# A change to a kernel

A Trainium2 kernel in raw Bass. Each change is traced through the code before it is run; then its result is given, and at the end why.

## The inputs

From the reference program:

~~~python
kernel_name = 'mk_hybrid_d1_jaxref_r8_90fca9'
~~~

The reference program's inputs, by name, type and shape:

~~~text
L0_attn_a_x: float32 [4, 1024, 128]
L0_attn_a_omega_proj_w: float32 [2016, 128]
L0_attn_a_omega_proj_b: float32 [2016]
L0_attn_a_omega_out_w: float32 [128, 64]
L0_attn_a_omega_out_b: float32 [128]
L0_attn_a_vq_proj_in_w: float32 [64, 128]
L0_attn_a_vq_proj_in_b: float32 [64]
L0_attn_a_vq_proj_out_w: float32 [128, 64]
L0_attn_a_vq_proj_out_b: float32 [128]
L0_attn_a_codebook: float32 [32, 64]
L0_attn_a_omega_mix: float32 []
L0_attn_a_vq_mix: float32 []
L0_attn_a_norm_w: float32 [128]
L0_attn_b_Wq: float32 [16, 8, 128]
L0_attn_b_bq: float32 [16, 8]
L0_attn_b_Wk: float32 [16, 8, 128]
L0_attn_b_bk: float32 [16, 8]
L0_attn_b_Wv: float32 [16, 8, 128]
L0_attn_b_bv: float32 [16, 8]
L0_attn_b_Wo: float32 [128, 128]
L0_attn_b_bo: float32 [128]
L0_ffn_router_w: float32 [8, 128]
L0_ffn_w1: float32 [8, 128, 256]
L0_ffn_w2: float32 [8, 256, 128]
~~~

## The kernel

This version passes the check below. Parts that the changes do not touch are left out, as marked.

~~~python
from contextlib import ExitStack
import concourse.bass as bass
from concourse import mybir
ALU = mybir.AluOpType
ACT = mybir.ActivationFunctionType
AX = mybir.AxisListType
F32 = mybir.dt.float32
F32R = mybir.dt.float32r
I32 = mybir.dt.int32
U32 = mybir.dt.uint32
P = 128
B, L, D = 4, 1024, 128
TPB = L // P
BLK = 512
NBLK = B * L // BLK
TPK = BLK // P
LNA = 4
RMA = 2
OD = 64
VD, VC = 64, 32
E, HID = 8, 256
CH = HID // P
H, DH = 16, 8
HG = 4
NG = H // HG
RB = 32
STEPS = 2 * TPB
BSTEPS = NG * STEPS
LN_EPS, RMS_EPS, NORM_EPS = 1e-5, 1e-6, 1e-12
RSQRT_MAGIC = 1597463007.0
OMEGA_HALF = OD * OD // 2
C_ID, C_NMQ, C_NMK, C_IOTA, C_ONE, C_END = 0, 128, 129, 130, 162, 163
def ds(start, n):
    return bass.ds(start, n)
class Chain:
    def __init__(self, eng, sem):
        self.eng, self.sem, self.n, self.base = eng, sem, 0, 0
    def __call__(self, ins):
        self.n += 1
        ins.then_inc(self.sem, 1)
        self.eng.wait_ge(self.sem, self.base + self.n)
    def enter(self, rounds_done, per_round):
        self.base, self.n0 = rounds_done * per_round, self.n
    def leave(self, rounds, per_round):
        assert self.n - self.n0 == per_round, (self.n - self.n0, per_round)
        self.base, self.n = 0, self.n0 + rounds * per_round
FFN_CHAIN = 23
ATT_CHAIN = 44
def hybrid_layer(nc, a, out):
    ctx = ExitStack()
    with ctx:
        def sb(name, shape, dt=F32):
            return ctx.enter_context(nc.sbuf_tensor(name, shape, dt))
        def ps(name, shape, dt=F32):
            return ctx.enter_context(nc.psum_tensor(name, shape, dt))
        def sem(name):
            return ctx.enter_context(nc.semaphore(name))
# ... lines 58 to 62 left out
        w2s = sb("w2s", [P, E * CH, D])
        Km = sb("Km", [P, NG, HG, L], F32R)
        Q = sb("Q", [P, NG, L], F32R)
        PB = sb("PB", [P, 2, HG, BLK])
        SC = sb("SC", [P, 4096])
        VH = sb("VH", [P, 2048])
        Vg = sb("Vg", [P, 2, TPB, HG, RB])
        Kst = sb("Kst", [P, BLK], F32R)
        tr = sb("tr", [P, BLK], F32R)
# ... lines 72 to 91 left out
        one = cst[:, C_ONE:C_END].rearrange("p (a b c) -> p a b c", a=1, b=1)
        relu_b, sq_b = PB[:, 0], PB[:, 1]
        hTa = PB[:].rearrange("p a j n -> p (a j n)")
        w_om = SC[:]
        ob = SC[:, 0:1024].rearrange("p (t c) -> p t c", c=P)
        oT2 = SC[:, 1024:2048]
        MX = SC[:, 2048:2560].rearrange("p (t c) -> p t c", c=P)
# ... lines 99 to 103 left out
        hbA = w2f.rearrange("p (r t d) -> p r t d", r=LNA, d=D)
        par_buf = (VH[:], w2f)
        Vst = VH[:, 0:1024]
        hf = VH[:, 1024:2048].rearrange("p (u n) -> p u n", u=2)
        w1f = VH[:]
        wqf = Vg[:].rearrange("p a t j r -> p (a t j r)")[:, 0:2 * NG * P]
        st = sb("st", [P, LNA * TPK, 6])
        mv = sb("mv", [P, LNA * TPK, 2])
        ve = sb("ve", [P, LNA * TPK])
        rs = sb("rs", [P, LNA * TPK])
        nt = sb("nt", [P, LNA * TPK])
        ssq = sb("ssq", [P, NBLK * TPK])
        hsum = sb("hsum", [P, NBLK])
        hm = sb("hm", [P, B])
        lgT = sb("lgT", [E, BLK])
        lg = sb("lg", [P, TPK, E])
        m8 = sb("m8", [P, TPK, 8])
        ix = sb("ix", [P, TPK, 8], U32)
        ixf = sb("ixf", [P, TPK, 2])
        dd = sb("dd", [P, TPK])
        ed = sb("ed", [P, TPK])
        eds = sb("eds", [P, TPK])
        pr = sb("pr", [P, 2, TPK])
        wa = sb("wa", [P, TPK, E])
        wb = sb("wb", [P, TPK, E])
        mxp = sb("mxp", [P, TPB, HG])
        rc = sb("rc", [P, TPK, HG])
        vgf = Vg[:].rearrange("p a t j r -> p (a t j r)")
        Ub = vgf[0:OD, 1024:1280].rearrange("p (b j) -> p b j", b=B)
        Nn = SC[0:OD, 1024:1280].rearrange("p (b j) -> p b j", b=B)
        Wout = vgf[0:OD, 1280:1408]
        Wouth = vgf[0:OD, 1408:1536]
        Mg = SC[:, 1536:2048].rearrange("p (b d) -> p b d", b=B)
        wpi = vgf[:, 1536:1600]
        wpo = vgf[0:VD, 1600:1728]
        code = vgf[0:VC, 1728:1792]
        coden = vgf[0:VC, 1792:1856]
        bpb = vgf[0:B, 1856:1920]
        crow = SC[:, 2048:2560].rearrange("p (b d) -> p b d", b=B)
        row = lgT[0:1, :].rearrange("p (k d) -> p k d", k=4)
        cbrow = vgf[0:1, 1920:2048]
        bpc = sb("bpc", [VD, 1])
        v4 = sb("v4", [B, VD])
        v4n = sb("v4n", [B, VD])
        vT = sb("vT", [VD, B])
        vqT = sb("vqT", [VD, B])
        vnT = sb("vnT", [VD, B])
        cnT = sb("cnT", [VD, VC])
        ssn = sb("ssn", [VC, 2])
        rsn = sb("rsn", [VC, 2])
        ntn = sb("ntn", [VC, 2])
        sc4 = sb("sc4", [B, VC])
        m84 = sb("m84", [B, 8])
        ix4 = sb("ix4", [B, 8], U32)
        if4 = sb("if4", [B, 1])
        oh = sb("oh", [B, VC])
        ohT = sb("ohT", [VC, B])
        pad = sb("pad", [1, 1])
        bvc = sb("bvc", [P, 1])
        mix = small[:, 0:1]
        vqm = small[:, 1:2]
        six = ps("six", [P, 6, BLK])
        big, s1 = six[:, 0:4], six[:, 4:6]
        se = six[:, 0:2]
        sm = six[:, 2:6].rearrange("p (r a) n -> p r (a n)", a=2)
        acc = ps("acc", [P, BLK])
        misc = ps("misc", [P, BLK])
        S = {n: sem(n) for n in (
            "x0_loaded", "x1_loaded", "x2_loaded", "x3_loaded", "cst_loaded", "w1_loaded", "w2_loaded",
            "wom_loaded", "vq_loaded", "attw_loaded", "wqk_loaded", "ub_loaded", "bu0_loaded", "bu1_loaded",
            "dve_step", "h_ready", "lnt_done", "ht_ready", "hlo_ready",
            "w1_split", "rw_split", "wqk_split", "km_zeroed", "pool_zeroed", "fills_done",
            "hm_ready", "vqp_done", "par_done", "par_taken", "ubt_done", "nn_ready", "om_done", "om_taken",
            "cn_ready", "cnt_done", "cnt_taken", "vsc_done", "oh_ready", "oht_done", "oht_taken", "code_done",
            "vq_ready", "crow_done", "crow_ready", "mg_ready", "cb_ready", "cbr_done", "cbr_taken", "cbb_done",
            "cbb_ready", "a2_done", "a2_sq", "t_ready", "x1_ready",
            "router_done", "lgt_stored", "lg_done", "lg_taken", "d_ready", "ed_ready",
            "hid_done", "relu_done", "sqv_done", "sqa_done", "y_done", "comb_done",
            "s2_done", "s1_done", "pv_done", "exp_done", "max_done", "acc_stored",
            "qkp_done", "qkp_taken", "qk_split", "km_stored", "mx_ready", "mxt_done", "q_shifted",
            "ot_done", "o_normed", "obt_done", "obt_stored", "wo_done", "x_added", "x_biased",
            "v_done", "v_stored", "vg_ready", "out_stored", "mx_zeroed")}
        G_ = S.__getitem__
        x_loaded = [G_(f"x{b}_loaded") for b in range(B)]
        block = ctx.enter_context(nc.Block())
        def ln_count(kind, n):
            return NBLK * kind + n + 1
        def bank_a1(n):
            return misc[:] if n % 2 == 0 else acc[:]
        @block.sync
        def _(sp):
            xv = a["x"].rearrange("b (p i) d -> p b (i d)", p=P)
            for b in range(B):
                sp.dma_start(x[:, b * L:(b + 1) * L], xv[:, b, :]).then_inc(x_loaded[b], 16)
                if b == 0:
                    sp.dma_start(cst[:], a["cst"]).then_inc(G_("cst_loaded"), 16)
            sp.dma_start(w1f.rearrange("p (e h) -> p e h", e=E),
                         a["w1"].rearrange("e d h -> d e h")).then_inc(G_("w1_loaded"), 16)
            sp.dma_start(w_om, a["w_om"]).then_inc(G_("wom_loaded"), 16)
            for dst, src in ((Wout, a["woutT"]), (wpi, a["wpiT"]), (wpo, a["wpoT"]), (code, a["cb"]),
                             (row[0:1, 0, :], a["bpo"]), (row[0:1, 1, :], a["bout"]), (row[0:1, 2, :], a["bo"]),
                             (bpc[:], a["bpi"].rearrange("a n -> n a")), (bpb, a["bpi"].broadcast_to([B, VD])),
                             (mix, a["mix"].broadcast_to([P, 1])), (vqm, a["vqm"].broadcast_to([P, 1])),
                             (nwb[:], a["nw"].broadcast_to([P, D])), (bvc[:], a["bv"].rearrange("a n -> n a"))):
                sp.dma_start(dst, src).then_inc(G_("vq_loaded"), 16)
            for dst, src in ((wqf[:, 0:NG * P], a["wqs"]), (wqf[:, NG * P:2 * NG * P], a["wks"]),
                             (rwf[:], a["rwT"])):
                sp.dma_start(dst, src).then_inc(G_("wqk_loaded"), 16)
            for dst, src in ((wvT[:], a["wvT"]), (woT[:], a["woT"]), (bqk[:, 0:NG], a["bqs"]),
                             (bqk[:, NG:2 * NG], a["bks"])):
                sp.dma_start(dst, src).then_inc(G_("attw_loaded"), 16)
            for hv in range(2):
                if hv == 0:
                    sp.wait_ge(G_("w1_split"), 2)
                else:
                    sp.wait_ge(G_("lnt_done"), NBLK)
                sp.dma_start(par_buf[hv][32:32 + B, :], a["b_om"][:, hv * OMEGA_HALF:(hv + 1) * OMEGA_HALF]
                             .broadcast_to([B, OMEGA_HALF])).then_inc(G_(f"bu{hv}_loaded"), 16)
            for hv in range(2):
                sp.wait_ge(G_("par_taken"), 4 * (hv + 1))
                for b in range(B):
                    sp.dma_start(Ub[hv * 32:(hv + 1) * 32, b, :],
                                 par_buf[hv][b:b + 1, :].rearrange("o (i j) -> o i j", j=OD)
                                 ).then_inc(G_("ub_loaded"), 16)
            sp.wait_ge(G_("ub_loaded"), 32 * B)
            sp.dma_start(w2s[:], a["w2"].rearrange("e (c h) d -> h (e c) d", c=CH)).then_inc(G_("w2_loaded"), 16)
            def spread_keys(done, g):
                for half in range(2):
                    sp.wait_ge(G_("qk_split"), 4 * done + 2 * half + 1)
                    for j in range(HG):
                        sp.dma_start(Km[RB * j:RB * (j + 1), g, j, half * BLK:(half + 1) * BLK].bitcast(F32),
                                     Kst[RB * j:RB * (j + 1), :].bitcast(F32)).then_inc(G_("km_stored"), 16)
            sp.wait_ge(G_("km_zeroed"), 1)
# ... lines 237 to 251 left out
        def _(pl):
# ... lines 253 to 262 left out
            for g in range(NG):
                ins = pl.memset(Km[:, g].bitcast(F32), 0.0)
            ins.then_inc(G_("km_zeroed"), 1)
            def residual_add(n):
                pl.wait_ge(G_("t_ready"), n + 1)
                pl.tensor_tensor(x[:, n * BLK:(n + 1) * BLK], x[:, n * BLK:(n + 1) * BLK], tA[:, n % 2, :],
                                 ALU.add).then_inc(G_("x1_ready"), 1)
            def low_part(kind, n):
                m = NBLK * (kind - 1) + n + 1
                pl.wait_ge(G_("ht_ready"), ln_count(kind, n))
                pl.tensor_tensor(hTl[:, ds((n % 4) * BLK, BLK)], hf_block(n), hTh[:, ds((n % 4) * BLK, BLK)]
                                 .bitcast(F32), ALU.subtract).then_inc(G_("hlo_ready"), 1)
                return m
            def hf_block(n):
                return VH[:, ds(1024 + (n % 2) * BLK, BLK)]
# ... lines 278 to 294 left out
            def bias_block(n):
                pl.wait_ge(G_("h_ready"), ln_count(2, n))
                xb = x[:, ds(n * BLK, BLK)].rearrange("p (t c) -> p t c", c=D)
                pl.tensor_tensor(xb, xb, cbb[:].rearrange("p (o c) -> p o c", o=1).broadcast_to([P, TPK, D]),
                                 ALU.add).then_inc(G_("x_biased"), 1)
            def group_values(g):
                v = Vst.rearrange("p (t h d) -> p t h d", t=TPB, d=DH)[:, :, HG * g:HG * (g + 1), :]
                pl.tensor_tensor(Vg[:, g % 2, :, :, 0:DH], v, one.broadcast_to([P, TPB, HG, DH]), ALU.mult).then_inc(G_("vg_ready"), 1)
            low_part(2, 0)
            low_part(2, 1)
# ... lines 305 to 309 left out
            bias_block(1)
            def attention_batch(b, last):
                group_values(1)
                if not last:
                    for u in range(2):
                        low_part(2, 2 * b + 2 + u)
                        bias_block(2 * b + 2 + u)
                for g in (2, 3):
                    pl.wait_ge(G_("pv_done"), BSTEPS * b + STEPS * (g - 1))
                    group_values(g)
                if not last:
                    pl.wait_ge(G_("v_stored"), 2 * b + 4)
                    pl.wait_ge(G_("pv_done"), BSTEPS * b + STEPS * 3)
                    group_values(0)
                if not last:
                    pl.wait_ge(G_("pv_done"), BSTEPS * b + BSTEPS)
            with pl.Fori(0, B - 1) as b:
                attention_batch(b, False)
# ... lines 328 to 332 left out
        def _(act):
            def ht_out(kind, n, guard=None):
                act.wait_ge(G_("lnt_done"), ln_count(kind, n))
                if guard is not None:
                    act.wait_ge(*guard)
                act.activation(VH[:, ds(1024 + (n % 2) * BLK, BLK)], misc[:], ACT.Copy)
                act.activation(hTh[:, ds((n % 4) * BLK, BLK)], misc[:], ACT.Copy).then_inc(G_("ht_ready"), 1)
# ... lines 340 to 354 left out
            def lo_free(kind, n):
                return G_("hlo_ready"), NBLK * (kind - 1) + n - 1
            def experts_block(f, n, last, beside=None):
                N = NBLK * f + n
                act.wait_ge(G_("router_done"), N + 1)
                act.activation(lgT[:], s1[0:E, 0, :], ACT.Copy).then_inc(G_("lgt_stored"), 1)
                for e in range(E):
# ... lines 362 to 364 left out
                        if c == 0 and not (f == 0 and n_is(n, 0) and e < 2):
                            act.wait_ge(G_("sqv_done"), E * N + e - 1)
                        act.activation(relu_b[:, q % 4, :], big[:, q % 2, :], ACT.Relu
                                       ).then_inc(G_("relu_done"), 1)
                    act.wait_ge(G_("relu_done"), CH * E * N + CH * e + 2)
                    if not (f == 0 and n_is(n, 0) and e < 2):
                        act.wait_ge(G_("y_done"), E * N + e - 1)
                    act.activation(sq_b[:, 2 * (e % 2) + 1, :], relu_b[:, (CH * e + 1) % 4, :], ACT.Square
                                   ).then_inc(G_("sqa_done"), 1)
                    if e == 1:
                        act.wait_ge(G_("d_ready"), N + 1)
                        act.activation(ed[:], dd[:], ACT.Exp).then_inc(G_("ed_ready"), 1)
                    if e == 6 and not last:
                        ht_out(2 * f + 1, n + 1, lo_free(2 * f + 1, n + 1))
                    if beside:
                        beside(e)
            def n_is(n, v):
                return isinstance(n, int) and n == v
            def experts(f):
                experts_block(f, 0, False, attention_end if f else None)
                with act.Fori(1, NBLK - 1) as n:
                    experts_block(f, n, False)
                experts_block(f, NBLK - 1, True, None if f else attention_start)
            def attention_start(e):
                if e == 0:
                    act.wait_ge(G_("attw_loaded"), 64)
                    act.activation(bqs, bqk[:, 0:NG], ACT.Copy, scale=DH ** -0.5).then_inc(G_("cb_ready"), 1)
                    act.wait_ge(G_("cb_ready"), 1)
                elif e in (1, 5):
                    ht_out(2, e // 5)
                elif e in (3, 4, 7):
                    proj_out(0, {3: 0, 4: 1, 7: 2}[e], 0)
            def attention_end(e):
                if e in (2, 3):
                    output_rows(B - 1, e - 2)
            def proj_out(count, task, g):
                act.wait_ge(G_("qkp_done"), count + task + 1)
                if not (isinstance(count, int) and count + task < 1):
                    act.wait_ge(G_("qk_split"), count + task)
                bias = bqs[:, g:g + 1] if task % 2 else bqk[:, NG + g:NG + g + 1]
                scale = DH ** -0.5 if task % 2 else 1.0
                act.activation(qf[:, task % 2, :], misc[:], ACT.Identity, bias=bias, scale=scale)
                act.activation(tr[:], misc[:], ACT.Identity, bias=bias, scale=scale
                               ).then_inc(G_("qkp_taken"), 1)
            def v_out(count, r):
                act.wait_ge(G_("v_done"), count + r + 1)
                act.activation(Vst[:, r * BLK:(r + 1) * BLK], misc[:], ACT.Copy).then_inc(G_("v_stored"), 1)
            bqs = small[:, 8:8 + NG]
            experts(0)
            proj_out(0, 3, 0)
            for r in range(2):
                v_out(0, r)
            for t in range(4):
                proj_out(4, t, 1)
            def output_rows(b, r):
                act.wait_ge(G_("obt_done"), 2 * b + r + 1)
                act.activation(oT2[:, r * BLK:(r + 1) * BLK], misc[:], ACT.Copy).then_inc(G_("obt_stored"), 1)
            def attention_batch(b, first, last):
                for k in range(BSTEPS):
                    g, kk = divmod(k, STEPS)
                    for j in range(HG):
                        act.wait_ge(G_("s2_done"), HG * (BSTEPS * b + k) + j + 1)
                        if j == 0 and not (first and k < 2):
                            act.wait_ge(G_("pv_done"), BSTEPS * b + k - 1)
                        act.activation(PB[:, k % 2, j, :], se[:, j % 2, :], ACT.Exp).then_inc(G_("exp_done"), 1)
                    if kk in (0, 8) and k > 0:
                        acc_out(b, k // 8 - 1, first)
                    if k == 0 and not first:
                        acc_out(b - 1, 7)
                    if k in (3, 8) and not first:
                        output_rows(b - 1, k // 8)
                    if kk in (4, 5, 6, 7) and not (last and g >= 2):
                        proj_out(4 * (4 * b + g + 2), kk - 4, (g + 2) % NG)
                    if not last and g == 3 and kk in (9, 10):
                        if kk == 9:
                            act.wait_ge(G_("vg_ready"), 4 * b + 4)
                        v_out(2 * b + 2, kk - 9)
                    if not last and g in (0, 1) and kk == 14:
                        ht_out(2, 2 * b + 2 + g, (G_("hlo_ready"), NBLK + 2 * b + 1 + g))
                    if last and g == 3 and kk == 9:
                        ht_out(3, 0, (G_("v_done"), 2 * B))
            def acc_out(b, i, first=False):
                act.wait_ge(G_("pv_done"), BSTEPS * b + 8 * (i + 1))
                if not (first and i == 0):
                    act.wait_ge(G_("ot_done"), 8 * b + i)
                act.activation(accS, acc[:], ACT.Copy).then_inc(G_("acc_stored"), 1)
            attention_batch(0, True, False)
            with act.Fori(1, B - 1) as b:
                attention_batch(b, False, False)
            attention_batch(B - 1, False, True)
            acc_out(B - 1, 7)
            experts(1)
        @block.vector
        def _(dve):
            link = Chain(dve, G_("dve_step"))
            def rsqrt(v, y, t):
                yi = y.bitcast(I32)
                link(dve.tensor_scalar(yi, v.bitcast(I32), 1, None, ALU.arith_shift_right))
                link(dve.tensor_scalar(yi, yi, -1.0, RSQRT_MAGIC, ALU.mult, ALU.add))
                for _ in range(3):
                    link(dve.tensor_tensor(t, y, y, ALU.mult))
                    link(dve.scalar_tensor_tensor(out=t, in0=t, scalar=-0.5, in1=v, op0=ALU.mult, op1=ALU.mult))
                    link(dve.scalar_tensor_tensor(out=y, in0=t, scalar=1.5, in1=y, op0=ALU.add, op1=ALU.mult))
            def ln_stats(n, tiles=TPK):
                for i in range(tiles):
                    ins = dve.bn_stats(st[:, i, :], x[:, ds(n * BLK + i * D, D)])
                link(ins)
                dve.memset(pad[:], 0.0)
                for i in range(tiles):
                    ins = dve.bn_aggr(mv[:, i, :], st[:, i, :])
                link(ins)
                link(dve.tensor_scalar(ve[:, 0:tiles], mv[:, 0:tiles, 1], LN_EPS, None, ALU.add))
            def ln_rsqrt(tiles=TPK):
                rsqrt(ve[:, 0:tiles], rs[:, 0:tiles], nt[:, 0:tiles])
            def ln_apply(n, dst, k):
                for i in range(TPK):
                    c = k * TPK + i
                    ins = dve.tensor_scalar(dst[:, i, :], x[:, ds(n * BLK + i * D, D)], mv[:, c, 0:1],
                                            rs[:, c:c + 1], ALU.subtract, ALU.mult)
                ins.then_inc(G_("h_ready"), 1)
            def ln_norm(kind, n):
                if not (kind == 1 and n_is(n, 0)):
                    dve.wait_ge(G_("lnt_done"), ln_count(kind, n) - 1)
                ln_apply(n, hb, 0)
            def layer_norm(kind, n):
                ln_stats(n)
                ln_rsqrt()
                ln_norm(kind, n)
            def n_is(n, v):
                return isinstance(n, int) and n == v
            def over_b(ap):
                return ap.broadcast_to([ap.shape[0], B, D])
# ... lines 497 to 522 left out
            def omega_params(c):
                dve.wait_ge(G_(f"bu{c // 4}_loaded"), 16)
                dve.wait_ge(G_("par_done"), c + 1)
                buf, cols = par_buf[c // 4], slice((c % 4) * BLK, (c % 4 + 1) * BLK)
                dve.tensor_tensor(buf[0:B, cols], big[0:B, c % 4, :], buf[32:32 + B, cols], ALU.add
                                  ).then_inc(G_("par_taken"), 1)
# ... lines 529 to 568 left out
            for s in range(3):
# ... lines 570 to 572 left out
                if s == 0:
                    dve.scalar_tensor_tensor(out=y, in0=z, scalar=1.0 / 6.0, in1=over_b(Wouth.rearrange(
                        "p (o d) -> p o d", o=1)), op0=ALU.mult, op1=ALU.add).then_inc(G_("om_taken"), 1)
                elif s == 1:
                    dve.tensor_tensor(y, z, over_b(Wout.rearrange("p (o d) -> p o d", o=1)), ALU.add
                                      ).then_inc(G_("om_taken"), 1)
                else:
                    link(dve.tensor_tensor(y, z, over_b(Wout.rearrange("p (o d) -> p o d", o=1)), ALU.add))
            dve.scalar_tensor_tensor(out=Mg[0:OD], in0=Mg[0:OD], scalar=mix[0:OD, :], in1=over_b(idb[0:OD]),
# ... lines 582 to 600 left out
            def add_expert(f, n, e):
                N = NBLK * f + n
                dve.wait_ge(G_("y_done"), E * N + e + 1)
                if not (f == 0 and n_is(n, 0) and e == 0):
                    dve.wait_ge(G_("comb_done"), E * N + e)
                for i in range(TPK):
                    xt = x[:, ds(n * BLK + i * D, D)]
                    ins = dve.scalar_tensor_tensor(out=xt, in0=big[:, 2 + e % 2, i * D:(i + 1) * D],
                                                   scalar=wexp[:, i * E + e:i * E + e + 1], in1=xt,
                                                   op0=ALU.mult, op1=ALU.add)
                ins.then_inc(G_("comb_done"), 1)
# ... lines 612 to 627 left out
                link(dve.tensor_scalar(eds[:], ed[:], 1.0, None, ALU.add))
                link(dve.reciprocal(pr[:, 0, :], eds[:]))
                link(dve.tensor_tensor(pr[:, 1, :], ed[:], pr[:, 0, :], ALU.mult))
                io = iota[:, 0:E].rearrange("p (o e) -> p o e", o=1).broadcast_to([P, TPK, E])
                for s, w in enumerate((wa, wb)):
                    ins = dve.tensor_tensor(w[:], io, ixf[:, :, s:s + 1].broadcast_to([P, TPK, E]), ALU.is_equal)
                link(ins)
                for s, w in enumerate((wa, wb)):
                    ins = dve.tensor_tensor(w[:], w[:], pr[:, s, :].rearrange("p (t o) -> p t o", o=1)
                                            .broadcast_to([P, TPK, E]), ALU.mult)
                link(ins)
                link(dve.tensor_tensor(wexp[:], wa[:].rearrange("p t e -> p (t e)"),
                                       wb[:].rearrange("p t e -> p (t e)"), ALU.add))
            def experts_block(f, n, last, beside=None):
                N = NBLK * f + n
                for e in range(E):
                    dve.wait_ge(G_("relu_done"), CH * E * N + CH * e + 1)
                    if not (f == 0 and n_is(n, 0) and e < 2):
                        dve.wait_ge(G_("y_done"), E * N + e - 1)
                    rl = relu_b[:, (CH * e) % 4, :]
                    dve.tensor_tensor(sq_b[:, 2 * (e % 2), :], rl, rl, ALU.mult).then_inc(G_("sqv_done"), 1)
                    if e == 0 and not n_is(n, 0):
                        add_expert(f, n - 1, E - 1)
                    if e == 1:
                        top_two(N)
                        expert_weights(N)
                    if e == 2:
                        add_expert(f, n, 0)
                    if e >= 2:
                        add_expert(f, n, e - 1)
                    if not last and e == 3:
                        if f == 0:
                            dve.wait_ge(G_("x1_ready"), NBLK)
                        ln_stats(n + 1)
                    if not last and e == 4:
                        ln_rsqrt()
                    if not last and e == 5:
                        ln_norm(2 * f + 1, n + 1)
                    if beside:
                        beside(e)
            def experts(f):
                experts_block(f, 0, False, attention_end if f else None)
                with dve.Fori(1, NBLK - 1) as n:
                    link.enter(n - 1, FFN_CHAIN)
                    experts_block(f, n, False)
                    link.leave(NBLK - 2, FFN_CHAIN)
                experts_block(f, NBLK - 1, True, None if f else attention_start)
                add_expert(f, NBLK - 1, E - 1)
            def attention_start(e):
                if e == 0:
                    layer_norm(2, 0)
                elif e == 2:
                    ln_stats(1)
                elif e == 3:
                    ln_rsqrt()
                    ln_norm(2, 1)
                    split_out(0, 0, 0)
                elif e == 4:
                    split_out(0, 1, 0)
                elif e == 7:
                    split_out(0, 2, 0)
            def attention_end(e):
                if e == 0:
                    normalise(B - 1, 7)
                elif e in (4, 5):
                    add_output(B - 1, e - 4)
            def split_out(count, task, g):
                dve.wait_ge(G_("qkp_taken"), count + task + 1)
                u = task // 2
                if task % 2:
                    dst, mask = Q[:, g, u * BLK:(u + 1) * BLK], nmq
                else:
                    dst, mask = Kst[:], nmk
                    if not (isinstance(count, int) and count + task == 0):
                        dve.wait_ge(G_("km_stored"), count * 32 + u * 64)
                dve.scalar_tensor_tensor(out=dst, in0=tr[:].bitcast(F32), scalar=mask, in1=qf[:, task % 2, :],
                                         op0=ALU.mult, op1=ALU.add).then_inc(G_("qk_split"), 1)
            def maxima(count, kk):
                for i in range(2):
                    t, j = kk // 2, 2 * (kk % 2) + i
                    dve.wait_ge(G_("s1_done"), count + 2 * kk + i + 1)
                    dve.reduce_max(mxp[:, t, j:j + 1], sm[:, i, :], AX.X).then_inc(G_("max_done"), 1)
            def minus_max(count, half):
                dve.wait_ge(G_("max_done"), count + STEPS * (half + 1))
                mh = MX.rearrange("p t (j r) -> p t j r", r=RB)
                mq = mxp[:, TPK * half:TPK * (half + 1)]
                link(dve.tensor_scalar(mh[:, :, :, 24].bitcast(F32R), mq, -1.0, None, ALU.mult))
                dve.scalar_tensor_tensor(out=mh[:, :, :, 25], in0=mq, scalar=-1.0, in1=mh[:, :, :, 24],
                                         op0=ALU.mult, op1=ALU.subtract).then_inc(G_("mx_ready"), 1)
            def shift_queries(count, g, half):
                dve.wait_ge(G_("mxt_done"), count + half + 1)
                qh = Q[:, g, half * BLK:(half + 1) * BLK]
                dve.tensor_tensor(qh, misc[:], qh.bitcast(F32), ALU.add).then_inc(G_("q_shifted"), 1)
            def normalise(b, i):
                g, u = i // 2, i % 2
                dve.wait_ge(G_("ot_done"), 8 * b + i + 1)
                o4 = misc[:].rearrange("p (t j r) -> p t j r", t=TPK, r=RB)
                link(dve.reciprocal(rc[:], o4[:, :, :, DH]))
                dst = ob[:, TPK * u:TPK * (u + 1), HG * DH * g:HG * DH * (g + 1)]
                dve.tensor_tensor(dst.rearrange("p t (j d) -> p t j d", d=DH), o4[:, :, :, 0:DH],
                                  rc[:].rearrange("p t (j o) -> p t j o", o=1).broadcast_to([P, TPK, HG, DH]),
                                  ALU.mult).then_inc(G_("o_normed"), 1)
            experts(0)
            dve.wait_ge(G_("mx_zeroed"), 1)
            split_out(0, 3, 0)
            for kk in range(STEPS):
                maxima(0, kk)
                if kk in (2, 4, 6, 8):
                    split_out(4, kk // 2 - 1, 1)
                if kk == 7:
                    minus_max(0, 0)
                if kk == 10:
                    shift_queries(0, 0, 0)
            minus_max(0, 1)
            def add_output(b, r):
                dve.wait_ge(G_("wo_done"), 2 * b + r + 1)
                dve.wait_ge(G_("x_biased"), 2 * b + r + 1)
                xb = x[:, ds(b * L + r * BLK, BLK)]
                dve.tensor_tensor(xb, misc[:], xb, ALU.add).then_inc(G_("x_added"), 1)
            def attention_batch(b, first, last):
                for k in range(BSTEPS):
                    g, kk = divmod(k, STEPS)
                    more = not (last and g == 3)
                    nxt = 4 * b + g + 1
                    if k == 1 and not first:
                        normalise(b - 1, 7)
                    if kk == 2:
                        shift_queries(2 * (4 * b + g), g, 1)
                    if kk == 3 and g > 0:
                        normalise(b, 2 * g - 1)
                    if k in (9, 10) and not first:
                        add_output(b - 1, k - 9)
                    if kk == 11 and more:
                        shift_queries(2 * nxt, (g + 1) % NG, 0)
                    if kk == 12:
                        normalise(b, 2 * g)
                    if more:
                        maxima(2 * STEPS * nxt, kk)
                    if kk in (4, 5, 6, 7) and not (last and g >= 2):
                        split_out(4 * (4 * b + g + 2), kk - 4, (g + 2) % NG)
                    if kk == 8 and more:
                        minus_max(2 * STEPS * nxt, 0)
                    if kk == 15 and more:
                        minus_max(2 * STEPS * nxt, 1)
                    if not last and g in (0, 1):
                        n = 2 * b + 2 + g
                        if kk == 8:
# ... lines 775 to 777 left out
                        if kk == 12:
                            ln_norm(2, n)
                    if last and g == 3 and kk == 4:
                        layer_norm(3, 0)
            attention_batch(0, True, False)
# ... lines 783 to 789 left out
        def _(pe):
            def ln_transpose(kind, n):
                pe.wait_ge(G_("h_ready"), ln_count(kind, n))
                for i in range(TPK):
                    ins = pe.transpose(misc[:, i * P:(i + 1) * P], hb[:, i, :], ident)
                ins.then_inc(G_("lnt_done"), 1)
# ... lines 796 to 815 left out
            def omega_params(c):
                if c >= 4:
                    pe.wait_ge(G_("par_taken"), c - 3)
                pe.matmul(big[0:B, c % 4, :], hm[:], w_om[:, c * BLK:(c + 1) * BLK], start=True, stop=True
                          ).then_inc(G_("par_done"), 1)
# ... lines 821 to 845 left out
            for s in range(3):
                if s:
                    pe.wait_ge(G_("om_taken"), s)
                for b in range(B):
                    ins = pe.matmul(acc[0:OD, b * D:(b + 1) * D], Nn[:, b, :], Wout if s == 0 else Mg[0:OD, b, :],
                                    start=True, stop=True)
                ins.then_inc(G_("om_done"), 1)
            pe.wait_ge(G_("crow_ready"), 1)
            pe.wait_ge(G_("mg_ready"), 1)
            for n in range(NBLK):
                if n >= 4:
                    pe.wait_ge(G_("t_ready"), n - 3)
                for i in range(TPK):
                    T = n * TPK + i
# ... lines 860 to 866 left out
            def n_is(n, v):
                return isinstance(n, int) and n == v
            def three(dst, wh, wl, hoff, width=BLK):
                hh, hl = hTh[:, ds(hoff, width)], hTl[:, ds(hoff, width)]
                pe.matmul(dst, wh, hh, start=True, stop=False)
                pe.matmul(dst, wl, hh, start=False, stop=False)
                return pe.matmul(dst, wh, hl, start=False, stop=True)
            def expert_out(N, e):
                pe.wait_ge(G_("sqv_done"), E * N + e + 1)
                pe.wait_ge(G_("sqa_done"), E * N + e + 1)
                if not (n_is(N, 0) and e < 2):
                    pe.wait_ge(G_("comb_done"), E * N + e - 1)
                for i in range(TPK):
                    for c in range(CH):
                        ins = pe.matmul(big[:, 2 + e % 2, i * D:(i + 1) * D],
                                        sq_b[:, 2 * (e % 2) + c, i * P:(i + 1) * P], w2s[:, CH * e + c, :],
                                        start=(c == 0), stop=(c == CH - 1))
                ins.then_inc(G_("y_done"), 1)
            def experts_block(f, n, last, beside=None):
                N = NBLK * f + n
# ... lines 887 to 889 left out
                for e in range(E):
# ... lines 891 to 907 left out
                    if e > 0:
                        expert_out(N, e - 1)
                    if e == 6 and not last:
                        pe.wait_ge(G_("ht_ready"), ln_count(2 * f + 1, n))
                        ln_transpose(2 * f + 1, n + 1)
                    if beside:
                        beside(e)
            def experts(f):
                if f == 0:
                    pe.wait_ge(G_("rw_split"), 2)
                    pe.wait_ge(G_("w1_split"), 2)
                    pe.wait_ge(G_("w2_loaded"), 16)
                experts_block(f, 0, False, attention_end if f else None)
                with pe.Fori(1, NBLK - 1) as n:
                    experts_block(f, n, False)
                experts_block(f, NBLK - 1, True, None if f else attention_start)
                expert_out(NBLK * f + NBLK - 1, E - 1)
            def attention_start(e):
                if e == 0:
                    pe.wait_ge(G_("wqk_split"), 4)
                    ln_transpose(2, 0)
                elif e == 2:
                    pe.wait_ge(G_("hlo_ready"), NBLK + 1)
                    project(0, 0, 0, 0)
                elif e == 3:
                    pe.wait_ge(G_("qkp_taken"), 1)
                    project(0, 1, 0, 0)
                elif e == 4:
                    pe.wait_ge(G_("qkp_taken"), 2)
                    ln_transpose(2, 1)
                elif e == 6:
                    pe.wait_ge(G_("hlo_ready"), NBLK + 2)
                    project(0, 2, 0, 0)
                elif e == 7:
                    pe.wait_ge(G_("qkp_taken"), 3)
                    project(0, 3, 0, 0)
            def attention_end(e):
                if e == 0:
                    turn_output(B - 1, 7)
                elif e == 1:
                    pe.wait_ge(G_("o_normed"), 8 * B)
                    output_transpose(B - 1, 0)
                elif e == 2:
                    pe.wait_ge(G_("obt_stored"), 2 * B - 1)
                    output_transpose(B - 1, 1)
                elif e == 3:
                    output_times_wo(B - 1, 0)
                elif e == 4:
                    pe.wait_ge(G_("x_added"), 2 * B - 1)
                    output_times_wo(B - 1, 1)
                elif e == 5:
                    pe.wait_ge(G_("x_added"), 2 * B)
            def project(count, task, g, b):
                wh, wl = ((wkh, wkl), (wqh, wql))[task % 2]
                three(misc[:], wh[:, g, :], wl[:, g, :], (b % 2) * 2 * BLK + (task // 2) * BLK
                      ).then_inc(G_("qkp_done"), 1)
            def values(r):
                for i in range(TPK):
                    ins = pe.matmul(misc[:, i * P:(i + 1) * P], hf[:, r, i * P:(i + 1) * P], wvT[:],
                                    start=True, stop=True)
                ins.then_inc(G_("v_done"), 1)
            def first_pass(count, g, kk, i):
                t, j = kk // 2, 2 * (kk % 2) + i
                if not (isinstance(count, int) and count == 0 and kk == 0):
                    pe.wait_ge(G_("max_done"), count + 2 * kk + i - 1)
                for th in range(2):
                    ins = pe.matmul(sm[:, i, th * BLK:(th + 1) * BLK], Q[:, g, t * P:(t + 1) * P],
                                    Km[:, g, j, th * BLK:(th + 1) * BLK], start=True, stop=True)
                ins.then_inc(G_("s1_done"), 1)
            def turn_maxima(count, half):
                pe.wait_ge(G_("mx_ready"), count + half + 1)
                for i in range(TPK):
                    ins = pe.transpose(misc[:, i * P:(i + 1) * P], MX[:, i, :], ident)
                ins.then_inc(G_("mxt_done"), 1)
            def turn_output(b, i):
                pe.wait_ge(G_("acc_stored"), 8 * b + i + 1)
                for t in range(TPK):
                    ins = pe.transpose(misc[:, t * P:(t + 1) * P], accS[:, t * P:(t + 1) * P], ident)
                ins.then_inc(G_("ot_done"), 1)
            def group_ready(done, g):
                pe.wait_ge(G_("qk_split"), 4 * done + 4)
                pe.wait_ge(G_("km_stored"), 128 * done + 128)
            experts(0)
            pe.wait_ge(G_("comb_done"), E * NBLK)
            pe.wait_ge(G_("qkp_taken"), 4)
            values(0)
            group_ready(0, 0)
            for kk in range(STEPS):
                if kk == 0:
                    pe.wait_ge(G_("v_stored"), 1)
                    values(1)
                elif kk == 1:
                    pe.wait_ge(G_("v_stored"), 2)
                    project(4, 0, 1, 0)
                elif kk in (3, 5, 7):
                    pe.wait_ge(G_("qkp_taken"), 4 + kk // 2)
                    project(4, kk // 2, 1, 0)
                elif kk == 10:
                    pe.wait_ge(G_("qkp_taken"), 8)
                    turn_maxima(0, 0)
                for i in range(2):
                    first_pass(0, 0, kk, i)
            pe.wait_ge(G_("q_shifted"), 1)
            def output_transpose(b, r):
                for t in range(TPK):
                    ins = pe.transpose(misc[:, t * P:(t + 1) * P], ob[:, TPK * r + t, :], ident)
                ins.then_inc(G_("obt_done"), 1)
            def output_times_wo(b, r):
                if r == 0:
                    pe.wait_ge(G_("obt_stored"), 2 * b + 2)
                for t in range(TPK):
                    c = (TPK * r + t) * P
                    ins = pe.matmul(misc[:, t * P:(t + 1) * P], oT2[:, c:c + P], woT[:], start=True, stop=True)
                ins.then_inc(G_("wo_done"), 1)
            def attention_batch(b, first, last):
                prev = None if first else (G_("o_normed"), 8 * b - 1)
                for k in range(BSTEPS):
                    g, kk = divmod(k, STEPS)
                    Gn = 4 * b + g
                    more = not (last and g == 3)
                    u, t = divmod(kk, TPB)
                    def second_pass(j):
                        if not (first and k == 0 and j < 2):
                            pe.wait_ge(G_("exp_done"), HG * (BSTEPS * b + k) + j - 1)
                        pe.matmul(se[:, j % 2, :], Km[:, g, j, t * P:(t + 1) * P],
                                  Q[:, g, u * BLK:(u + 1) * BLK], start=True, stop=True
                                  ).then_inc(G_("s2_done"), 1)
                    if kk == 0:
                        pe.wait_ge(G_("q_shifted"), 2 * Gn + 1)
                        if more:
                            group_ready(Gn + 1, (g + 1) % NG)
                    if kk == 8:
                        pe.wait_ge(G_("q_shifted"), 2 * Gn + 2)
                    second_pass(0)
                    second_pass(1)
                    if k > 0:
                        times_values(b, k - 1, first)
                    elif not first:
                        times_values(b - 1, BSTEPS - 1)
                    second_pass(2)
                    second_pass(3)
                    task = None
                    if kk == 2:
                        task = (turn_maxima, (2 * Gn, 1), "q_shifted", 2 * Gn + 2)
                    if kk == 3 and g > 0:
                        task = (turn_output, (b, 2 * g - 1), "o_normed", 8 * b + 2 * g)
                    if not first and k == 1:
                        task = (turn_output, (b - 1, 7), "o_normed", 8 * b)
                    if not first and k in (3, 8):
                        task = (output_transpose, (b - 1, k // 8), "obt_stored", 2 * b - 1 + k // 8)
                    if not first and k in (9, 10):
                        task = (output_times_wo, (b - 1, k - 9), "x_added", 2 * b + k - 10)
                    if kk in (4, 5, 6, 7) and not (last and g >= 2):
                        if g == 2 and kk == 4:
                            pe.wait_ge(G_("hlo_ready"), NBLK + 2 * b + 4)
                        task = (project, (0, kk - 4, (g + 2) % NG, b + g // 2), "qkp_taken", 4 * (Gn + 2) + kk - 3)
                    if kk in (9, 10) and g == 3 and not last:
                        task = (values, (kk - 9,), "v_stored", 2 * b + 3 + kk - 9)
                    if kk == 11 and more:
                        task = (turn_maxima, (2 * (Gn + 1), 0), "q_shifted", 2 * (Gn + 1) + 1)
                    if last and g == 3 and kk == 8:
                        task = (ln_transpose, (3, 0), "ht_ready", ln_count(3, 0))
                    if kk == 14 and g < 2 and not last:
                        task = (ln_transpose, (2, 2 * b + 2 + g), "ht_ready", ln_count(2, 2 * b + 2 + g))
                    if kk == 12:
                        task = (turn_output, (b, 2 * g), "o_normed", 8 * b + 2 * g + 1)
                    if task:
                        if prev is not None:
                            pe.wait_ge(*prev)
                        task[0](*task[1])
                        prev = (G_(task[2]), task[3])
                    if more:
                        first_pass(2 * STEPS * (Gn + 1), (g + 1) % NG, kk, 0)
                        first_pass(2 * STEPS * (Gn + 1), (g + 1) % NG, kk, 1)
            def times_values(b, k, first=False):
                g, kk = divmod(k, STEPS)
                t = kk % TPB
                pe.wait_ge(G_("exp_done"), HG * (BSTEPS * b + k + 1))
                if kk == 0:
                    pe.wait_ge(G_("vg_ready"), 4 * b + g + 1)
                if t == 0 and not (first and k == 0):
                    pe.wait_ge(G_("acc_stored"), 8 * b + k // 8)
                for j in range(HG):
                    ins = pe.matmul(acc[RB * j:RB * (j + 1), :], Vg[:, g % 2, t, j, :], PB[:, k % 2, j, :],
                                    start=(t == 0), stop=(t == TPB - 1))
                ins.then_inc(G_("pv_done"), 1)
            attention_batch(0, True, False)
            with pe.Fori(1, B - 1) as b:
                attention_batch(b, False, False)
            attention_batch(B - 1, False, True)
            times_values(B - 1, BSTEPS - 1)
            pe.wait_ge(G_("o_normed"), 8 * B - 1)
            experts(1)
def kernel(**inputs):
    import numpy as np
    import concourse.bacc as bacc
# ... lines 1104 to 1111 left out
    def stacked(w):
        o = np.zeros((D, NG, HG, RB), np.float32)
        t = w.reshape(NG, HG, DH, D).transpose(3, 0, 1, 2)
        for k in range(3):
            o[:, :, :, k * DH:(k + 1) * DH] = t
        return o.reshape(D, NG * P)
    def stacked_bias(v, one):
        o = np.zeros((NG, HG, RB), np.float32)
        for k in range(3):
            o[:, :, k * DH:(k + 1) * DH] = v.reshape(NG, HG, DH)
        o[:, :, 3 * DH:3 * DH + 2] = one
        return o.reshape(NG, P).T
# ... lines 1124 to 1145 left out
    for name, v in arrays.items():
        v = np.ascontiguousarray(v)
        feeds[f"in_{name}"] = v
        aps[name] = nc.dram_tensor(f"in_{name}", v.shape, mybir.dt.from_np(v.dtype), kind="ExternalInput").ap()
    res = nc.dram_tensor("out_0", (B, L, D), F32, kind="ExternalOutput").ap()
# ... lines 1151 to 1154 left out
~~~

## The check

Each version is built for the chip and then run in the instruction-level simulator with its race detector on. The run must end, and the outputs must be finite and agree with the reference within bounds. A version can fail by a data race, a semaphore race, a deadlock, NaN or inf, wrong values, a read of memory that it has not written, or a refusal by the build. The simulator fills memory that was never written with NaN and refuses most reads of bytes that still belong to an earlier tile.

## Change 1, to the kernel above

~~~diff
--- before.py
+++ after.py
@@ -165,6 +165,7 @@
         six = ps("six", [P, 6, BLK])
         big, s1 = six[:, 0:4], six[:, 4:6]
         se = six[:, 0:2]
+        sl = six[:, 0:HG]
         sm = six[:, 2:6].rearrange("p (r a) n -> p r (a n)", a=2)
         acc = ps("acc", [P, BLK])
         misc = ps("misc", [P, BLK])
@@ -426,7 +427,8 @@
                         act.wait_ge(G_("s2_done"), HG * (BSTEPS * b + k) + j + 1)
                         if j == 0 and not (first and k < 2):
                             act.wait_ge(G_("pv_done"), BSTEPS * b + k - 1)
-                        act.activation(PB[:, k % 2, j, :], se[:, j % 2, :], ACT.Exp).then_inc(G_("exp_done"), 1)
+                        scores = sl[:, j, :] if last and g == NG - 1 else se[:, j % 2, :]
+                        act.activation(PB[:, k % 2, j, :], scores, ACT.Exp).then_inc(G_("exp_done"), 1)
                     if kk in (0, 8) and k > 0:
                         acc_out(b, k // 8 - 1, first)
                     if k == 0 and not first:
@@ -689,8 +691,8 @@
             def attention_end(e):
                 if e == 0:
                     normalise(B - 1, 7)
-                elif e in (4, 5):
-                    add_output(B - 1, e - 4)
+                elif e in (3, 4):
+                    add_output(B - 1, e - 3)
             def split_out(count, task, g):
                 dve.wait_ge(G_("qkp_taken"), count + task + 1)
                 u = task // 2
@@ -1027,9 +1029,11 @@
                     more = not (last and g == 3)
                     u, t = divmod(kk, TPB)
                     def second_pass(j):
+                        banks = 2 if more else HG
                         if not (first and k == 0 and j < 2):
-                            pe.wait_ge(G_("exp_done"), HG * (BSTEPS * b + k) + j - 1)
-                        pe.matmul(se[:, j % 2, :], Km[:, g, j, t * P:(t + 1) * P],
+                            free = banks if kk or j > 1 else 2
+                            pe.wait_ge(G_("exp_done"), HG * (BSTEPS * b + k) + j - free + 1)
+                        pe.matmul(sl[:, j % banks, :], Km[:, g, j, t * P:(t + 1) * P],
                                   Q[:, g, u * BLK:(u + 1) * BLK], start=True, stop=True
                                   ).then_inc(G_("s2_done"), 1)
                     if kk == 0:
~~~

### Trace

1. The hunks in order.
   - Hunk 1 names `sl = six[:, 0:HG]`, PSUM banks 0 to 3 of `six`.
   - Hunk 2 makes ScalarE's exp read `sl[:, j, :]` when `last and g == NG - 1`, and `se[:, j % 2, :]` otherwise.
   - Hunk 3 moves VectorE's `add_output(B - 1, r)` in `attention_end` from e = 4, 5 to e = 3, 4.
   - Hunk 4 makes PE's `second_pass` use 4 banks when `more` is false, and loosens its `exp_done` wait through `free`.

2. Hunk 1, overlap. `sm = six[:, 2:6]` is viewed as `p r (a n)` with a = 2. So `sm[:, 0]` is banks 2 and 3, and `sm[:, 1]` is banks 4 and 5. `sl[:, 2]` and `sl[:, 3]` are therefore the two halves of `sm[:, 0]`. Each `sl[:, j, :]` is 512 fp32, one bank, so each matmul output stays legal. No space is added.

3. Do reader and writer agree on banks? On PE, `more = not (last and g == 3)`. On ScalarE the condition is `last and g == NG - 1`, with NG = 4. The two match. With banks = 2, `sl[:, j % 2]` equals `se[:, j % 2]`. With banks = 4, j % 4 = j. Both ends use the same bank, and `s2_done` counts are unchanged.

4. Is the new reuse wait right against ScalarE? Let K = 64·3 + k.
   - k = 48, kk = 0: j = 0 has free = 2 and waits for 4K − 1, which covers exp (47, j = 2), the last reader of bank 0. j = 1 waits for 4K, which covers exp (47, 3), the last reader of bank 1.
   - k = 48, j = 2: free = 4, waits for 4K − 1. j = 3 waits for 4K. ScalarE has no reads of banks 2 and 3 outstanding there.
   - k = 49, j = 0: waits for 4K − 3, which is exp (48, 0), the prior reader of bank 0. j = 3 waits for 4K, exp (48, 3).
   - k = 63 follows the same pattern.
   Against ScalarE the four-bank rotation is ordered by these counts.

5. Who else used banks 2 and 3 just before? In group g = 2 of the last batch, k = 32..47, `more` is true, so PE runs `first_pass(..., kk, 0)` into `sm[:, 0]`. VectorE reads it in `maxima` by `dve.reduce_max(mxp[:, t, j:j + 1], sm[:, i, :], AX.X).then_inc(G_("max_done"), 1)`. With count = 32·15 = 480, the last read of `sm[:, 0]` is kk = 15, i = 0. Its increment takes `max_done` to 480 + 31 = 511. The question is whether PE waits for 511 before `second_pass(2)` at k = 48.

6. PE's `max_done` waits are in `first_pass`: `pe.wait_ge(G_("max_done"), count + 2 * kk + i - 1)`. At kk = 15, i = 0 the value is 509. At i = 1 it is 510. Before the change, nothing wrote banks 2 and 3 again until after PE's `mx_ready` wait at k = 50 (step 9), so 510 was enough there.

7. PE's stream from that point is as follows.
   - k = 47 ends with `first_pass(15, 1)`, behind `max_done` ≥ 510.
   - k = 48 starts with `q_shifted` ≥ 2·15 + 1 = 31. That increment comes from `shift_queries(2 * nxt, ..., 0)` at VectorE's kk = 11, before `maxima` at kk = 15. `group_ready` is skipped because `more` is false.
   - `second_pass(0)` and `second_pass(1)` wait only on `exp_done`.
   - `times_values(b, 47)` waits on `exp_done` ≥ 4K. Its kk is 15 and t is 7, so neither the `vg_ready` nor the `acc_stored` wait is present.
   - `second_pass(2)` waits on `exp_done` ≥ 4K − 1 and writes bank 2. `second_pass(3)` waits for 4K and writes bank 3.
   No direct wait reaches 511.

8. Could `exp_done` carry the order indirectly? ScalarE's exps at k = 47 wait on `s2_done` and `pv_done`, both incremented by PE. The `acc_out` calls wait on `pv_done` and `ot_done`, also PE. `proj_out` is skipped for `last and g >= 2`. The latest VectorE events PE has observed are `q_shifted`, the `o_normed` waits and `max_done` 510. VectorE's `o_normed` at kk = 12 precedes the kk = 15 `maxima` in its queue, so it says nothing about that later read. GpSimd's `group_values` waits on `pv_done` only, which adds no VectorE edge after kk = 15.

9. Does a later wait help? The `mx_ready` from `minus_max(480, 1)`, which waits for `max_done` 512, is seen by PE at kk = 2 of g = 3 in `turn_maxima`. That is k = 50, after the writes at k = 48 (banks 2 and 3) and at k = 49. It does not protect them.

10. How wide is the window? The reduce of `sm[:, 0]` covers 1024 fp32 in PSUM at 1× on VectorE, over a microsecond. PE meanwhile issues two first-pass matmuls, two second-pass matmuls and four value matmuls. The exps for k = 48 are not needed. The overlap is plausible. On any timing, the write and the read lie on different engines with no semaphore between them. The Trainium skill's PSUM page says a TensorE write and a VectorE read on one bank and quadrant at once raise a collision and spoil the read, and asks for semaphore guards by bank. A spoilt maximum would only shift the softmax; the missing order is the primary fault.

11. Hunk 3, deadlock check, N = 8.
   - `add_output(B - 1, 0)` at VectorE e = 3 waits on `wo_done` 7, from PE's e = 3 `output_times_wo(B - 1, 0)`. That waits on `obt_stored` 8, from ScalarE's e = 3 `output_rows`, which waits on `obt_done` from PE e = 2.
   - PE e = 3 runs `expert_out(N, 2)`, needing `sqv_done` for e = 2 and `comb_done` E·N + 1, both earlier on VectorE.
   - At e = 4, PE waits on `x_added` 2B − 1 = 7, now given at VectorE e = 3. PE's `expert_out(N, 3)` needs `sqv_done` for e = 3, already issued.
   No cycle is found in the printed lines. Part of PE's `experts_block` is left out and is not guessed at.

12. After the loop, PE's `times_values(B - 1, BSTEPS - 1)` waits for every exp, so `experts(1)` reuses banks 0 to 3 after ScalarE's last read of them. `add_output` and `add_expert` touch `x` on the same engine at different blocks, 6 and 7 against 0. Nothing new arises there.

13. Weighing: the bank mapping, the exp counts and the moved residual add hold. The write of `sl[:, 2]` at k = 48 of the last batch is ordered after `max_done` 510 but not 511, while VectorE's read of banks 2 and 3 carries the 511th increment. `sl[:, 3]` has the same gap. The forecast is that the race detector reports an unordered PSUM write against the `reduce_max` read, before any value comparison.

Verdict before the run: it fails with a data race (chance of passing: 4 in 100).

### Result

The version failed with a data race.

~~~text
PsumBankConflict: PSUM bank conflict (core 0): PE WRITE(six) and the earlier DVE READ(six) both use PSUM bank 2, partitions 0-31, and nothing orders them: the earlier instruction is DVE instruction #1868 and engine PE is only synchronized with DVE instructions through #1867.
Prior Instruction I-6981 : DVE TensorReduce wait:S[s1_done]>=511 out=[dt.float32@mxp_set+30:[[32, 128], [1, 1]]] in=[dt.float32@six_set+1024:[[3072, 128], [1, 1024]]] op=AluOpType.max axis=AxisListType.X  update:S[max_done]++1
Current Instruction I-13559 :  PE Matmult wait:S[exp_done]>=959 out=[dt.float32@six_set+1024:[[3072, 128], [1, 512]]] in=[dt.float32r@Q_set+3072:[[4096, 128], [1, 512]], dt.float32r@Km_set+14336:[[16384, 128], [1, 128]]] start_tensor_calc=True stop_tensor_calc=True tile_size=(128, 128) tile_position=(0, 0)  update:S[s2_done]++1
~~~

## Trying a fix

Steps 5 to 7 already found this fault: I-6981 is the `reduce_max` of `sm[:, 0]` that waits for `s1_done` 511, and I-13559 is `second_pass(2)` at k = 48, waiting only for `exp_done` 959. PE needs `max_done` 511 before `sl[:, 2]` and `sl[:, 3]`.

~~~diff
--- before.py
+++ after.py
@@ -1031,4 +1031,6 @@
                     def second_pass(j):
                         banks = 2 if more else HG
+                        if not more and kk == 0 and j == 2:
+                            pe.wait_ge(G_("max_done"), 2 * STEPS * (Gn + 1) - 1)
                         if not (first and k == 0 and j < 2):
                             free = banks if kk or j > 1 else 2
~~~

With Gn = 15 the new wait is for 2·16·16 − 1 = 511, so both reads of banks 2 and 3 precede their first reuse; PE's queue carries this to `second_pass(3)`. The 511th increment needs only `s1_done` 511, issued at k = 47, so no cycle arises. The 512th follows on the same engine. The remaining risk is the moved `add_output` beside left-out expert lines; its printed waits form no cycle. Chance of passing: 91 in 100.

The patched version passed the check.

The pass confirms that a `max_done` 511 wait closes the gap for banks 2 and 3; the patched version was not run on a chip. It cures the fault, giving up only the overlap of `second_pass(2)`, and of the PE work queued behind it, with that last read. "both reads of banks 2 and 3" miscounts: one `reduce_max` covers both. "needs only `s1_done` 511" omits VectorE's earlier queued waits, such as `ot_done` 29. Hunk 3 was not tested alone.

## Why change 1 failed

The deciding rule, stated by the message and by the Trainium skill's PSUM page, is that accesses of two engines to one bank and quadrant need an order. The page describes an error and wrong read data when they coincide, so a run on a chip can be harmed; whether the two overlap in time was not measured.

Before the change, `second_pass` stayed in banks 0 and 1, and PE passed `mx_ready`, which follows `max_done` 512, before it wrote banks 2 and 3 again.

The trace in hindsight. The forecast was right. Steps 5 to 7 decided it.

Step 9 rightly placed the `mx_ready` wait too late, at k = 50.

Step 10 is false in "would only shift the softmax": a spoilt read can miss the maximum, and the exp that follows has no printed clamp, so overflow is not excluded.

The failing run settles the missing order on bank 2. The pass of the patched version, which keeps the bank rotation and the moved `add_output`, agrees with steps 4 and 11 in the simulator. Step 11 rested partly on left-out lines of `experts_block`.

To carry over. When a rotation is widened into PSUM banks that another pass used, compare the last increment made by each old reader with the highest count the new writer has waited for, and where that falls short look for another wait, already passed, that carries the order. A producer's wait that trails its readers by one buffer does not by itself cover the final reads.
